# A change to a kernel

A Trainium2 kernel in Tile. Each change is traced through the code before it is run; then its result is given, and at the end why.

## The inputs

From the reference program:

~~~python
kernel_name = 'mk_perceiver_d2_seqx_r4_3895b4'
~~~

The reference program's inputs, by name, type and shape:

~~~text
x: float32 [64, 32, 256]
ctx_1024: float32 [64, 257, 256]
mask_SxS2_ik1: int32 [32, 257]
L0_xattn_Wq: float32 [256, 256]
L0_xattn_bq: float32 [256]
L0_xattn_Wk: float32 [256, 256]
L0_xattn_bk: float32 [256]
L0_xattn_Wv: float32 [256, 256]
L0_xattn_bv: float32 [256]
L0_attn_ln1_g: float32 [256]
L0_attn_ln1_b: float32 [256]
L0_attn_ln2_g: float32 [256]
L0_attn_ln2_b: float32 [256]
L0_attn_time_decay: float32 [256]
L0_attn_time_first: float32 [256]
L0_attn_tm_k: float32 [1, 1, 256]
L0_attn_tm_v: float32 [1, 1, 256]
L0_attn_tm_r: float32 [1, 1, 256]
L0_attn_Wk: float32 [256, 256]
L0_attn_Wv: float32 [256, 256]
L0_attn_Wr: float32 [256, 256]
L0_attn_Wo: float32 [256, 256]
L0_attn_cm_k: float32 [1, 1, 256]
L0_attn_cm_r: float32 [1, 1, 256]
L0_attn_Wck: float32 [1024, 256]
L0_attn_Wcr: float32 [256, 256]
L0_attn_Wcv: float32 [256, 1024]
L0_ffn_Wg: float32 [256, 8]
L0_ffn_We: float32 [8, 256, 256]
L0_ffn_be: float32 [8, 256]
L1_xattn_wq: float32 [256, 256]
L1_xattn_wk: float32 [128, 256]
L1_xattn_wv: float32 [128, 256]
L1_xattn_wo: float32 [256, 256]
L1_xattn_ln_gamma: float32 [256]
L1_xattn_ln_beta: float32 [256]
L1_attn_in_proj_w: float32 [1024, 256]
L1_attn_in_proj_b: float32 [1024]
L1_attn_conv_w: float32 [512, 1, 4]
L1_attn_conv_b: float32 [512]
L1_attn_x_proj_w: float32 [33, 512]
L1_attn_x_proj_b: float32 [33]
L1_attn_A_log: float32 [512, 16]
L1_attn_D: float32 [512]
L1_attn_out_proj_w: float32 [256, 512]
L1_attn_out_proj_b: float32 [256]
L1_attn_ln_gamma: float32 [256]
L1_attn_ln_beta: float32 [256]
L1_ffn_gate_w: float32 [8, 256]
L1_ffn_gate_b: float32 [8]
L1_ffn_rms_w: float32 [8]
L1_ffn_w1: float32 [8, 256, 512]
L1_ffn_b1: float32 [8, 512]
L1_ffn_w2: float32 [8, 512, 256]
L1_ffn_b2: float32 [8, 256]
~~~

## The kernel

This version passes the check below. Parts that the changes do not touch are left out, as marked.

~~~python
from contextlib import ExitStack
import concourse.bass as bass
import concourse.tile as tile
from concourse import mybir
from concourse.masks import make_identity
from concourse._compat import with_exitstack
F32 = mybir.dt.float32
BF16 = mybir.dt.bfloat16
I32 = mybir.dt.int32
AF = mybir.ActivationFunctionType
ALU = mybir.AluOpType
AX = mybir.AxisListType
P = 128
NB, T, S, D = 64, 32, 257, 256
NTOK = NB * T
NT = NTOK // P
NBLK = 4
BT = NTOK // NBLK
NEG = -1.0e9
BIG = -1.0e38
MAGIC = 12582912.0
LN_EPS = 1e-5
RMS_EPS = 1e-6
F32_EPS = 1.1920928955078125e-07
_CHAN = [
# ... lines 26 to 38 left out
NCHAN = _n
class Ctx:
    def after(self, later, earlier):
        self.tc.add_manual_dep(
            later.ins, earlier.ins.name,
            mybir.DependencyInfo(mybir.DependencyClass.NoSync, mybir.DependencyReason.DATA), reason="order",
        )
def _consts(k):
    nc, c = k.nc, k.const
    k.ident = c.tile([P, P], F32, name="ident", tag="ident")
    make_identity(nc, k.ident)
    k.identb = c.tile([P, P], BF16, name="identb", tag="identb")
    nc.vector.tensor_copy(k.identb, k.ident)
    k.ones = c.tile([P, P], F32, name="ones", tag="ones")
    nc.gpsimd.memset(k.ones, 1.0)
    k.bmask = c.tile([P, 4], F32, name="bmask", tag="bmask")
    nc.vector.tensor_reduce(k.bmask, k.ident.rearrange("p (j n) -> p j n", n=32), AX.X, ALU.add)
    k.chan = c.tile([P, NCHAN], F32, name="chan", tag="chan")
    nc.scalar.dma_start(k.chan, k.i["chan"])
def _chan(k, name, j=0):
    at = CHAN_AT[name] + j
    return k.chan[:, at : at + 1]
def _rsqrt(k, out, parts, tag, pool=None, eng=None):
# ... lines 62 to 64 left out
    v, r, t = (pool.tile([P, f], F32, name=f"rs_{q}", tag=f"rs_{q}{tag}")[:n] for q in "vrt")
    at = 0
    for in_, scale, eps in parts:
# ... lines 68 to 70 left out
    for step in range(3):
# ... lines 72 to 75 left out
def _moments(k, tiles, tag, pool=None):
    nc, pool = k.nc, pool or k.small
    mv = pool.tile([P, len(tiles), 2], F32, name="mv", tag=f"mv{tag}")
    for j, t in enumerate(tiles):
        st = pool.tile([P, 6], F32, name="st", tag=f"st{tag}")
        nc.vector.bn_stats(st, t)
        nc.vector.bn_aggr(mv[:, j, :], st)
    return mv
def _stats(k, tiles, tag, pool=None, eng=None):
    mv = _moments(k, tiles, tag, pool)
    rstd = (pool or k.small).tile([P, len(tiles)], F32, name="rstd", tag=f"rstd{tag}")
    _rsqrt(k, rstd, [(mv[:, :, 1], 1.0, LN_EPS)], tag, pool, eng)
    return mv, rstd
def _norm(k, out, x, mv, rstd, j):
    k.nc.vector.tensor_scalar(out, x, mv[:, j, 0:1], rstd[:, j : j + 1], ALU.subtract, ALU.mult)
def _to_channels(k, tiles, evac, new=None):
    for c in range(2):
        ps = new([P, BT], "tps") if new else k.psa.tile([P, BT], F32, name="tps", tag="a")
        for j, t in enumerate(tiles):
            k.nc.tensor.transpose(ps[:, j * P : (j + 1) * P], t[:, c * P : (c + 1) * P], k.ident)
        evac(c, ps)
def _load_w(k, pool, name, nk, n, eng=None):
    t = pool.tile([P, nk, n], F32, name=f"w_{name}", tag=f"w_{name}")
    (eng or k.nc.sync).dma_start(t, k.i[name].rearrange("(k p) n -> p k n", p=P))
    return t
def _stage0(k, pool):
    nc, i = k.nc, k.i
    w, blk, wk, ld = pool("w0", 1), pool("blk0", 1), pool("wk0", 2), pool("ld0", 2)
    sm0 = pool("small0", 3)
    pa, pb = pool("psa0", 2, space=bass.MemoryType.PSUM), pool("psb0", 2, space=bass.MemoryType.PSUM)
    raw = blk.tile([P, 2, 2, D], F32, name="raw0", tag="xT", bufs=3)
# ... lines 107 to 110 left out
    bv = w.tile([P, D], F32, name="bv", tag="bv")
    nc.scalar.dma_start(bv, i["L0_xattn_bv"].partition_broadcast(P))
    off = w.tile([P, S], I32, name="off", tag="off")
# ... lines 114 to 117 left out
    wqk = w.tile([P, 2, D], F32, name="wqk", tag="wqk")
    qkb, qbw, bb = (w.tile([P, n], F32, name=m, tag=m) for m, n in (("qkb", 2), ("qbw", 2), ("bb", 1)))
    for c in range(2):
        r = slice(c * P, (c + 1) * P)
        ps = pa.tile([P, D + 4], F32, name="wqk_ps", tag="a")
        for o in range(2):
            nc.tensor.matmul(ps[:, 0:D], wq[:, o, r], wkk[:, o, :], start=o == 0, stop=o == 1)
        for at, t, v in ((D, wkk, bq), (D + 1, wq, bk)):
# ... lines 126 to 130 left out
    ps = pb.tile([P, 1], F32, name="bb_ps", tag="b")
# ... lines 132 to 134 left out
    neg = w.tile([P, S], F32, name="neg", tag="neg")
    nc.gpsimd.memset(neg, NEG)
    am = w.tile([P, 8, NT], F32, name="am", tag="am")
    ss = w.tile([P, 8, NT], F32, name="ss", tag="ss")
    last = blk.tile([NB, D], F32, name="last", tag="last")
    nc.scalar.dma_start(last, i["ctx"][:, 2 * P, :])
    aml, ssl, dql, scl = (w.tile([NB, 1], F32, name=n, tag=n) for n in ("aml", "ssl", "dql", "scl"))
# ... lines 142 to 147 left out
    def head(b):
# ... lines 149 to 151 left out
        xn = blk.tile([P, 4, D], F32, name="xn", tag="xn")
        for j in range(4):
            _norm(k, xn[:, j, :], xs[j], mv, rstd, j)
        xnT = blk.tile([P, 2, BT], F32, name="xnT", tag="xT", bufs=3)
        _to_channels(
            k, [xn[:, j, :] for j in range(4)], lambda c, ps: nc.scalar.copy(xnT[:, c, :], ps),
            lambda shape, name: pa.tile(shape, F32, name=name, tag="a"),
# ... lines 159 to 161 left out
        qk = blk.tile([P, 2, BT], F32, name="qk", tag="xT", bufs=3)
        for d in range(2):
            ps = pa.tile([P, BT], F32, name="qkps", tag="a")
# ... lines 165 to 167 left out
        qb = sm0.tile([P, 4], F32, name="qb", tag="qb")
        ps = pb.tile([P, 4], F32, name="qbps", tag="b")
# ... lines 170 to 175 left out
        nc.scalar.activation(qb, ps, AF.Identity, bias=bb)
        return qk, qb
    def scales(g, cn):
        for t in range(8):
            junk = wk.tile([P, D], BF16, name="junk", tag="junk", bufs=1)
# ... lines 181 to 183 left out
        sc = sm0.tile([P, 8], F32, name="sc", tag="sc8")
        nc.vector.tensor_scalar(sc, a, 1e-8, None, ALU.max)
        nc.vector.reciprocal(sc, sc)
        scT_ps = pb.tile([8, P], F32, name="scT_ps", tag="b")
        nc.tensor.transpose(scT_ps, sc, k.ident)
        scT = sm0.tile([8, P], F32, name="scT", tag="scT")
# ... lines 190 to 192 left out
        scb = ld.tile([P, 4, S], F32, name="scb", tag="scb", bufs=1)
        nc.sync.dma_start(scb, k.scales[g].partition_broadcast(P))
        return scb
    def quantize(g, cT, scb):
        nc.gpsimd.tensor_tensor(cT, cT, scb.unsqueeze(1).to_broadcast([P, 2, 4, S]), ALU.mult)
        cq = ld.tile([P, 2, 4, S], BF16, name="cq", tag="cq", bufs=1)
        nc.vector.tensor_scalar(cq, cT, MAGIC, MAGIC, ALU.add, ALU.subtract)
        nc.sync.dma_start(k.cq[g], cq)
    def attend(b, j, qk, qb, cT, cn, cl):
        sc = pa.tile([P, S], F32, name="sc", tag="a")
# ... lines 203 to 209 left out
        s = wk.tile([P, S], F32, name="s", tag="s")
        nc.vector.tensor_scalar(s, sc, qb[:, j : j + 1], None, ALU.add)
        nc.vector.copy_predicated(s, off, neg)
        nm = sm0.tile([P, 1], F32, name="nm", tag="nm")
        nc.vector.tensor_reduce(nm, s, AX.X, ALU.max, negate=True)
        sm = sm0.tile([P, 1], F32, name="sm", tag="sm")
        nc.scalar.activation(s, s, AF.Exp, bias=nm, accum_out=sm)
        rs = sm0.tile([P, 1], F32, name="rs", tag="rs")
        nc.vector.reciprocal(rs, sm)
        pl = sm0.tile([P, 4], F32, name="pl", tag="pl", bufs=1)
        nc.gpsimd.tensor_scalar(pl, k.bmask, s[:, 2 * P : 2 * P + 1], None, ALU.mult)
        pt_ps = pb.tile([P, 3, P], F32, name="pt_ps", tag="b")
# ... lines 222 to 224 left out
        pt = wk.tile([P, 3, P], F32, name="pt", tag="pt")
        nc.scalar.copy(pt[:, 0:2, :], pt_ps[:, 0:2, :])
        nc.scalar.copy(pt[0:4, 2, :], pt_ps[0:4, 2, :])
        av_ps = pb.tile([P, D], F32, name="av_ps", tag="b")
# ... lines 229 to 233 left out
        av = wk.tile([P, D], F32, name="av", tag="av")
        nc.scalar.activation(av, av_ps, AF.Copy, scale=rs)
        avT_ps = pb.tile([P, 2, P], F32, name="avT_ps", tag="b")
        for c in range(2):
            nc.tensor.transpose(avT_ps[:, c, :], av[:, c * P : (c + 1) * P], k.ident)
        avT = wk.tile([P, 2, P], F32, name="avT", tag="avT")
        nc.scalar.copy(avT, avT_ps)
        o_ps = pb.tile([P, D], F32, name="o_ps", tag="b")
# ... lines 242 to 245 left out
    def block(b):
        qk, qb = head(b)
        for j in range(4):
            g = 4 * b + j
            cn = ld.tile([P, 4, 2, D], F32, name="cn", tag="cn")
            for e in range(4):
                nc.sync.dma_start(cn[:, e], i["ctx"][4 * g + e, 0 : 2 * P, :].rearrange("(m p) d -> p m d", p=P))
            cT = ld.tile([P, 2, 4, S], F32, name="cT", tag="cT")
            nc.sync.dma_start(cT, i["ctxT"][g])
            cl = ld.tile([4, D], F32, name="cl", tag="cl")
# ... lines 256 to 259 left out
    def steps():
        def of(dq, a, s, tag):
            _rsqrt(k, dq, [(s, 1.0 / D, RMS_EPS)], tag, blk)
            nc.vector.tensor_tensor(dq, dq, a, ALU.mult)
            nc.vector.tensor_scalar(dq, dq, 1e-5, 1.0 / 127.0, ALU.max, ALU.mult)
# ... lines 265 to 269 left out
        dT_ps = pb.tile([P, P], F32, name="dT_ps", tag="b")
        nc.tensor.transpose(dT_ps, cdq, k.ident)
        dT = blk.tile([P, P], F32, name="dT", tag="dT")
# ... lines 273 to 278 left out
def _quant_rows(k, src, floor, ints, am, eng=None):
    nc, n = k.nc, src.shape[1]
    nc.vector.tensor_reduce(am, src, AX.X, ALU.max, apply_absolute_value=True)
    sc = k.small.tile([P, n], F32, name="qsc", tag=f"q_sc{n}")
    nc.vector.tensor_scalar(sc, am, floor, 1.0 / 127.0, ALU.max, ALU.mult)
    nc.vector.reciprocal(sc, sc)
    for t in range(n):
        (eng or nc.vector).tensor_scalar(src[:, t, :], src[:, t, :], sc[:, t : t + 1], MAGIC, ALU.mult, ALU.add)
    nc.vector.tensor_scalar(ints, src, MAGIC, 127.0, ALU.subtract, ALU.min)
def _stage1(k, pool):
    nc, i = k.nc, k.i
    w, u, wk, sm1 = pool("w1", 1), pool("u1", 9), pool("wk1", 1), pool("small1", 2)
# ... lines 291 to 294 left out
    wdec = w.tile([P, 2], F32, name="wdec", tag="wdec")
    at = CHAN_AT["L0_attn_time_decay"]
    nc.scalar.activation(wdec, k.chan[:, at : at + 2], AF.Exp)
    nc.vector.tensor_scalar(wdec, wdec, -1.0, None, ALU.mult)
    at = CHAN_AT["L0_attn_time_first"]
    uw = w.tile([P, 2], F32, name="uw", tag="uw")
    nc.vector.tensor_tensor(uw, wdec, k.chan[:, at : at + 2], ALU.add)
    def padded(name, fill, shape=(16, T + 1)):
        t = w.tile([P, *shape], F32, name=name, tag=name)
        nc.gpsimd.memset(t, fill)
        return t
# ... lines 306 to 314 left out
    def seq(t):
        return t.rearrange("p b t -> p (b t)")
    def new(name):
        return u.tile([P, 16, T], F32, name=name, tag="u")
    def new_p(name):
        return u.tile([P, 16, T + 1], F32, name=name, tag="u")
    def ps(name):
        return pa.tile([P, BT], F32, name=name, tag="a")
    def rows(name):
        return wk.tile([P, 4, D], F32, name=name, tag="rows", bufs=3)
    def shift_mix(names):
        def mix(name):
            return wk.tile([P, 2, 16, T], F32, name=name, tag="mix", bufs=3)
# ... lines 328 to 340 left out
        return outs
    def project(wname, xT, o):
        p = ps("prj")
        for c in range(2):
            nc.tensor.matmul(p, wT[wname][:, c, o * P : (o + 1) * P], xT[:, c, :], start=c == 0, stop=c == 1)
        return p.rearrange("p (b t) -> p b t", t=T)
    def norm_to(xs, mean, scale, g, b):
        def evac(c, p):
            nc.scalar.activation(
                hT[:, c, :, 1:], p.rearrange("p (b t) -> p b t", t=T), AF.Identity,
                bias=_chan(k, b, c), scale=_chan(k, g, c),
            )
        hn = rows("hn")
        for j in range(4):
            nc.vector.tensor_scalar(hn[:, j, :], xs[:, j, :], mean[:, j, :], scale[:, j : j + 1], ALU.subtract, ALU.mult)
        _to_channels(k, [hn[:, j, :] for j in range(4)], evac, lambda shape, name: ps(name))
    def recur(c, xk, xv, xr, rw):
        uc = _chan(k, "L0_attn_time_first", c)
        kc, e1bc, e2bc, e2bvc = kp[c], e1b[c], e2b[c], e2bv[c]
        nc.scalar.copy(kc[:, :, 1:], project("k", xk, c))
        v = new("v")
        nc.scalar.copy(v, project("v", xv, c))
        sr = new("sr")
        nc.scalar.activation(sr, project("r", xr, c), AF.Sigmoid)
        pp = new_p("pp")
        nc.vector.tensor_tensor_scan(seq(pp), seq(wt[c]), seq(kc), BIG, ALU.add, ALU.max)
        q = pp[:, :, 0:T]
        nc.vector.scalar_tensor_tensor(q, kc[:, :, 1:], uc, q, ALU.add, ALU.subtract)
        for t, op, sign in ((e1bc, ALU.max, -1.0), (e2bc, ALU.min, 1.0)):
            nc.vector.tensor_scalar(t[:, :, 1:], q, uw[:, c : c + 1], 0.0, ALU.subtract, op)
            nc.scalar.activation(t[:, :, 1:], t[:, :, 1:], AF.Exp, scale=sign)
        nc.gpsimd.tensor_tensor(e2bvc[:, :, 1:], e2bc[:, :, 1:], v, ALU.mult)
        e1 = new("e1")
        nc.vector.tensor_scalar(e1, q, 0.0, None, ALU.max)
        nc.scalar.activation(e1, e1, AF.Exp, scale=-1.0)
        e2 = q
        nc.vector.tensor_scalar(e2, q, 0.0, None, ALU.min)
        nc.scalar.activation(e2, e2, AF.Exp)
        aa, bb = new_p("aa"), new_p("bb")
        nc.vector.tensor_tensor_scan(seq(bb), seq(e1bc), seq(e2bc), 0.0, ALU.mult, ALU.add)
        nc.vector.tensor_tensor_scan(seq(aa), seq(e1bc), seq(e2bvc), 0.0, ALU.mult, ALU.add)
        num, den = aa[:, :, 0:T], bb[:, :, 0:T]
        nc.gpsimd.tensor_tensor(v, e2, v, ALU.mult)
        nc.vector.tensor_tensor(den, e1, den, ALU.mult)
        nc.vector.tensor_tensor(den, den, e2, ALU.add)
        nc.vector.reciprocal(den, den)
        nc.vector.tensor_tensor(num, e1, num, ALU.mult)
        nc.vector.tensor_tensor(num, num, v, ALU.add)
        nc.gpsimd.tensor_tensor(sr, sr, den, ALU.mult)
        nc.vector.tensor_tensor(rw[:, c].rearrange("p (b t) -> p b t", t=T), num, sr, ALU.mult)
    def block(b):
# ... lines 392 to 394 left out
        r8 = sm1.tile([P, 8], F32, name="r8", tag="r8")
# ... lines 396 to 398 left out
        rw = wk.tile([P, 2, BT], F32, name="rw", tag="rw", bufs=1)
# ... lines 400 to 404 left out
        for j in range(0, 4, 2):
            p = pb.tile([P, 2, D], F32, name="wo", tag="b")
# ... lines 407 to 415 left out
        for j in range(0, 4, 2):
            p = pa.tile([P, 2, D], F32, name="cr", tag="a")
# ... lines 418 to 421 left out
        cvs = [pb.tile([P, 2, D], F32, name="cv", tag="b") for _ in range(2)]
        def up(h):
            p = ps("ck")
            for c in range(2):
                nc.tensor.matmul(p, wck[:, c, h * P : (h + 1) * P], xk[:, c, :], start=c == 0, stop=c == 1)
            kk = wk.tile([P, BT], F32, name="kk", tag="kk", bufs=3)
            nc.scalar.activation(kk, p, AF.Relu)
            nc.gpsimd.tensor_tensor(kk, kk, kk, ALU.mult)
            return kk
# ... lines 431 to 444 left out
def _stage2(k, pool):
    nc, i = k.nc, k.i
    E = 8
    w, wk, sm2 = pool("w2", 1), pool("wk2", 2), pool("small2", 2)
    pa = pool("psa2", 2, space=bass.MemoryType.PSUM)
    wg = _load_w(k, w, "L0_ffn_Wg", 2, E)
    we = w.tile([P, 2, E, D], F32, name="we", tag="we")
    for c in range(2):
        nc.sync.dma_start(we[:, c], i["L0_ffn_We"][:, c * P : (c + 1) * P, :].rearrange("e p d -> p e d"))
    be = w.tile([E, D], F32, name="be", tag="be")
    nc.scalar.dma_start(be, i["L0_ffn_be"])
    before = w.tile([P, E, E], F32, name="before", tag="before")
# ... lines 457 to 459 left out
    def block(b):
        xs = [k.x[b][:, j, :] for j in range(4)]
        mv, rstd = _stats(k, xs, "2", sm2)
        xn = wk.tile([P, 4, D], F32, name="xn", tag="xn", bufs=1)
        for j in range(4):
            _norm(k, xn[:, j, :], xs[j], mv, rstd, j)
        xT = wk.tile([P, 2, BT], F32, name="xT", tag="xT", bufs=1)
        _to_channels(
            k, [xn[:, j, :] for j in range(4)], lambda c, ps: nc.scalar.copy(xT[:, c, :], ps),
            lambda shape, name: pa.tile(shape, F32, name=name, tag="a"),
        )
        lg = pa.tile([P, 4, E], F32, name="lg", tag="a")
# ... lines 472 to 474 left out
        def rows(name):
            return sm2.tile([P, 4], F32, name=name, tag=name)
        def over(t):
            return t.unsqueeze(2).to_broadcast([P, 4, E])
        mx, sm = rows("mx"), rows("sm")
        pr = wk.tile([P, 4, E], F32, name="pr", tag="pr")
# ... lines 481 to 488 left out
        both = wk.tile([P, 4, D], F32, name="both", tag="xn", bufs=1)
# ... lines 490 to 494 left out
        rank = wk.tile([P, 4, E], F32, name="rank", tag="rank", bufs=1)
# ... lines 496 to 501 left out
        gT_ps = pa.tile([P, BT], F32, name="gT_ps", tag="a")
# ... lines 503 to 506 left out
        for j in range(4):
            r = slice(j * P, (j + 1) * P)
            ps = pa.tile([P, D], F32, name="beps", tag="a")
            nc.tensor.matmul(ps, gT[:, r], be, start=True, stop=True)
            nc.vector.tensor_tensor(xs[j], ps, xs[j], ALU.add)
            for e in range(0, E, 2):
                ps = pa.tile([P, 2, D], F32, name="weps", tag="a")
# ... lines 514 to 520 left out
def _weights_quant(k, w, wk):
# ... lines 522 to 524 left out
    for n in ("L1_xattn_wqT", "L1_xattn_wkvT", "L1_xattn_woT"):
        raw[n] = wk.tile([P, 2, D], F32, name=f"raw_{n}", tag=f"raw_{n}", bufs=1)
        nc.sync.dma_start(raw[n], i[n].rearrange("(k p) n -> p k n", p=P))
    sums = wk.tile([P, 4], F32, name="wsums", tag="wsums")
    for j, (_, n, lo, hi) in enumerate(parts):
        nc.vector.tensor_reduce(sums[:, j : j + 1], raw[n][:, :, lo:hi], AX.XY, ALU.add, apply_absolute_value=True)
    tot = k.ps.tile([P, 4], F32, name="wtot", tag="s")
    nc.tensor.matmul(tot, k.ones, sums, start=True, stop=True)
    mw = w.tile([P, 4], F32, name="mw", tag="mw")
    for j, (_, n, lo, hi) in enumerate(parts):
        nc.vector.tensor_scalar(mw[:, j : j + 1], tot[:, j : j + 1], 1.0 / ((hi - lo) * D), 1e-5, ALU.mult, ALU.max)
    sc = wk.tile([P, 4], F32, name="wsc", tag="wsc")
    nc.vector.reciprocal(sc, mw)
    wb = {n: w.tile([P, 2, D], BF16, name=f"b_{n}", tag=f"b_{n}") for n in raw}
    for j, (_, n, lo, hi) in enumerate(parts):
        r = wk.tile([P, 2, D], F32, name="wr", tag="wr")[:, :, 0 : hi - lo]
# ... lines 541 to 544 left out
def _stage3(k, w, tmp):
    nc, i = k.nc, k.i
    wq, wkv, wo, mw = _weights_quant(k, w, tmp)
    gamma = w.tile([P, D], F32, name="gamma3", tag="gamma3")
    beta = w.tile([P, D], F32, name="beta3", tag="beta3")
    nc.scalar.dma_start(gamma, i["L1_xattn_ln_gamma"].partition_broadcast(P))
    nc.scalar.dma_start(beta, i["L1_xattn_ln_beta"].partition_broadcast(P))
    half = w.tile([P, 2], F32, name="half", tag="half")
    nc.vector.tensor_reduce(half, k.ident.rearrange("p (i l d) -> p l i d", l=2, d=16), AX.XY, ALU.add)
    sel = w.tile([P, T], F32, name="sel", tag="sel")
    nc.vector.tensor_reduce(sel, k.ident.rearrange("p (l n g) -> p n l g", l=2, g=2), AX.XY, ALU.add)
    lgm = w.tile([P, 2, 2], F32, name="lgm", tag="lgm")
    nc.vector.tensor_reduce(lgm, k.ident.rearrange("p (l n g) -> p l g n", l=2, g=2), AX.X, ALU.add)
    lgm = lgm.rearrange("p l g -> p (l g)")
    each = w.tile([4, 4, T], F32, name="each", tag="each")
    nc.vector.tensor_copy(each, k.ident[0:4, 0:4].unsqueeze(2).to_broadcast([4, 4, T]))
    qsc = w.tile([P, 1], F32, name="qsc", tag="qsc")
    nc.vector.tensor_tensor(qsc, mw[:, 0:1], mw[:, 1:2], ALU.mult)
    nc.vector.tensor_scalar(qsc, qsc, 0.25 / 127.0, None, ALU.mult)
    osc = w.tile([P, 1], F32, name="osc", tag="osc")
    nc.vector.tensor_scalar(osc, mw[:, 3:4], 1.0 / 127.0, None, ALU.mult)
    def ps(shape, name, dt=F32):
        return k.ps.tile(shape, dt, name=name, tag="s")
    def pk(shape, name, dt=F32):
        return k.psp.tile(shape, dt, name=name, tag="p") if k.lent else ps(shape, name, dt)
    halves, tiles, ends = {}, {}, {}
    def queries(h):
# ... lines 572 to 575 left out
        xn = k.wk3.tile([P, 2, D], F32, name="xn3", tag="xn3")
        minus = k.small.tile([P, 2], F32, name="minus", tag="minus3")
# ... lines 578 to 580 left out
        v.xq = k.wk3.tile([P, 2, D], BF16, name="xq", tag="xq")
        am = k.small.tile([P, 2], F32, name="am", tag="q_am")
        _quant_rows(k, xn, 3.1622776e-11, v.xq, am)
        dq = v.dq = k.small.tile([P, 2], F32, name="dq", tag="dq")
# ... lines 585 to 587 left out
    def step(u, new, old):
        t, e = divmod(2 * u, 4)
        if new:
            if u % 4 == 0:
                if t // 2 not in halves:
                    queries(t // 2)
                halves[t // 2].o4 = k.wk3.tile([P, 2, 4, 2, 2, 16], F32, name="o4", tag="xn3")
# ... lines 595 to 610 left out
    def run(lo, hi, first=False, last=False):
        for u in range(lo, hi):
            step(u, True, not (first and u == lo))
            if u % 4 == 2 and not (last and u + 2 >= hi):
                queries(u // 4 + 1)
        if last:
            step(hi, False, True)
            ends.pop(hi + 1)()
    def finish(xs, o4):
# ... lines 620 to 626 left out
        ss = k.small.tile([P, 2], F32, name="ss", tag="q_ss")
        yq = k.wk3.tile([P, 2, D], BF16, name="yq", tag="yq", bufs=1)
        for f in range(2):
            nc.scalar.activation(yq[:, f, :], y[:, f, :], AF.Square, accum_out=ss[:, f : f + 1])
        am = k.small.tile([P, 2], F32, name="am", tag="q_am2")
        _quant_rows(k, y, 1e-8, yq, am, nc.gpsimd)
        dy = k.small.tile([P, 2], F32, name="dy", tag="dy")
# ... lines 634 to 636 left out
        def out():
            for f in range(2):
                yqT_ps = ps([P, 2, P], "yqT_ps", BF16)
                for c in range(2):
                    nc.tensor.transpose(yqT_ps[:, c, :], yq[:, f, c * P : (c + 1) * P], k.identb)
                yqT = k.wk3.tile([P, 2, P], BF16, name="yqT", tag="xqT")
                nc.scalar.copy(yqT, yqT_ps)
                wo_ps = ps([P, D], "wo_ps")
                for c in range(2):
                    nc.tensor.matmul(wo_ps, yqT[:, c, :], wo[:, c, :], start=c == 0, stop=c == 1)
                nc.vector.scalar_tensor_tensor(xs[f], wo_ps, dy[:, f : f + 1], xs[f], ALU.mult, ALU.add)
        return out
    def attend(g, j, xq, dq, o4):
        a = Ctx()
        cq = k.wk3.tile([P, 2, 4, S], BF16, name="cq3", tag="cq3")
        nc.sync.dma_start(cq, k.cq[g])
        kb = k.wk3.tile([P, 4, S], F32, name="kb", tag="kb", bufs=1)
# ... lines 654 to 657 left out
        xqT = k.wk3.tile([P, 2, P], BF16, name="xqT", tag="xqT")
# ... lines 659 to 662 left out
        q = k.wk3.tile([P, D], F32, name="q", tag="q_ol", bufs=1)
        nc.scalar.activation(q, q_ps, AF.Copy, scale=dq[:, j : j + 1])
# ... lines 665 to 669 left out
        vr = k.wk3.tile([4, P], F32, name="vr", tag="vr")
# ... lines 671 to 673 left out
        klm = k.small.tile([P, 4, 4], F32, name="klm", tag="klm")
# ... lines 675 to 680 left out
        qm = k.wk3.tile([P, 4, 2, T, 2], F32, name="qm", tag="qm", bufs=1)
# ... lines 682 to 686 left out
        nsl = k.small.tile([P, 4, 4], F32, name="nsl", tag="nsl")
        nc.scalar.activation(nsl, sl_ps, AF.Copy, scale=-1.0)
        od = k.wk3.tile([P, 4 * T, 2], F32, name="od", tag="od", bufs=1)
        od4 = od.rearrange("p (e n) g -> p e (n g)", e=4)
        sm = k.small.tile([P, 4, 4], F32, name="sm", tag="sm3")
        nm = k.small.tile([P, 4, 4], F32, name="nm", tag="nm3")
        vs, kTs, ws = {}, {}, {}
        def keys(e):
# ... lines 695 to 697 left out
            kTs[e] = k.wk3.tile([P, 2, 2 * P], F32, name="kT", tag="kT")
# ... lines 699 to 707 left out
            vs[e] = k.wk3.tile([P, 2, 2, P], F32, name="v", tag="v")
# ... lines 709 to 712 left out
        def scores(e, h0):
            hs = range(h0, h0 + 2)
            sc = {h: ps([P, 2, 2 * P], "sc") for h in hs}
            for f in range(2):
                for h in hs:
                    r = slice(32 * h, 32 * h + 32)
                    nc.tensor.matmul(
                        sc[h][:, f, :], qm[r, e + f].rearrange("p l n g -> p (l n g)"), kTs[e][r, f, :],
                        start=True, stop=True,
                    )
            for h in hs:
                nc.vector.tensor_reduce(nm[:, e : e + 2, h], sc[h], AX.X, ALU.max, negate=True)
            n2 = nm[:, e : e + 2, h0 : h0 + 2]
            nc.vector.tensor_tensor(n2, n2, nsl[:, e : e + 2, h0 : h0 + 2], ALU.min)
            w_ = ws[e, h0 // 2] = k.wk3.tile([P, 2, 2, 2 * P], F32, name="p", tag="p", bufs=3)
            for h in hs:
                for f in range(2):
                    nc.scalar.activation(
                        w_[:, f, h - h0, :], sc[h][:, f, :], AF.Exp, bias=nm[:, e + f, h : h + 1],
                        accum_out=sm[:, e + f, h : h + 1],
                    )
        def sums(e):
            if k.idle:
                oT_ps = k.psu.tile([P, 2, 2, 2 * T], F32, name="oT_ps", tag="u")
            else:
                oT_ps = pk([P, 2, 2, 2 * T], "oT_ps")
            for f in range(2):
                pts = []
                for hp in range(2):
                    pt_ps = ps([P, 2, 2, P], "pt_ps")
                    for h in range(2):
                        for m in range(2):
                            nc.tensor.transpose(pt_ps[:, h, m, :], ws[e, hp][:, f, h, m * P : (m + 1) * P], k.ident)
                    pt = k.wk3.tile([P, 2, 2, P], F32, name="pt", tag="pt")
                    nc.scalar.copy(pt, pt_ps)
                    pts.append(pt)
                ob = oT_ps[:, f].rearrange("p l q -> p (l q)")
                for m in range(2):
                    for h in range(4):
                        r = slice(32 * h, 32 * h + 32)
                        nc.tensor.matmul(
                            ob[r], vs[e][:, m, f, r], pts[h // 2][:, h % 2, m, :],
                            start=m == 0, stop=m == 1, skip_group_check=True,
                        )
            o2 = od4[:, e : e + 2]
            nc.scalar.activation(o2, oT_ps[:, :, 0], AF.Copy, scale=half[:, 0:1])
            nc.vector.scalar_tensor_tensor(o2, oT_ps[:, :, 1], half[:, 1:2], o2, ALU.mult, ALU.add)
        def back():
            rp = k.small.tile([P, 2, 4, 4], F32, name="rp", tag="rp3", bufs=1)
            rs, pl = rp[:, 0], rp[:, 1]
            nc.vector.tensor_tensor(pl, nm, nsl, ALU.subtract)
            nc.scalar.activation(pl, pl, AF.Exp)
            nc.vector.tensor_tensor(sm, sm, pl, ALU.add)
            nc.vector.reciprocal(rs, sm)
            nc.vector.tensor_tensor(pl, pl, rs, ALU.mult)
            rsm = k.small.tile([P, 2, 4, 4, 4], F32, name="rsm", tag="rsm", bufs=1)
            nc.vector.tensor_tensor(
                rsm.rearrange("p w e q i -> p (w e) q i"),
                rp.rearrange("p w e i -> p (w e) i").unsqueeze(2).to_broadcast([P, 8, 4, 4]),
                lgm.unsqueeze(1).unsqueeze(3).to_broadcast([P, 8, 4, 4]), ALU.mult,
            )
            rt_ps = ps([P, 2, 16], "rt_ps")
            for e in range(4):
                nc.tensor.matmul(
                    rt_ps[32 * e : 32 * e + 32], sel, rsm[:, :, e].rearrange("p w q i -> p w (q i)"), start=True, stop=True,
                )
            rt = k.small.tile([P, 2, 2, 4, 2], F32, name="rt", tag="rt3", bufs=1)
            nc.scalar.activation(
                rt.rearrange("p w g i l -> p w l g i"), rt_ps.rearrange("p w (l g i) -> p w l g i", l=2, g=2),
                AF.Copy, scale=mw[:, 2:3],
            )
            def over(w_):
                return rt[:, w_].rearrange("p g i l -> p g (i l)").unsqueeze(3).to_broadcast([P, 2, 8, 16])
            po_ps = ps([P, 2, 8, 16], "po_ps")
            for g2 in range(2):
                nc.tensor.transpose(po_ps[:, g2].rearrange("p q d -> p (q d)"), od[:, :, g2], k.ident)
            o = o4[:, j].rearrange("p i l g d -> p g (i l) d")
            nc.vector.tensor_tensor(o, po_ps, over(0), ALU.mult)
            vl_ps = ps([P, 8, 16], "vl_ps")
            nc.tensor.matmul(vl_ps.rearrange("p q d -> p (q d)"), each.rearrange("f e n -> f (e n)"), vr, start=True, stop=True)
            t = k.wk3.tile([P, 2, 8, 16], F32, name="ol", tag="q_ol", bufs=1)
            nc.vector.tensor_tensor(t, vl_ps.unsqueeze(1).to_broadcast([P, 2, 8, 16]), over(1), ALU.mult)
            nc.gpsimd.tensor_tensor(o, o, t, ALU.add)
        a.keys, a.scores, a.sums, a.back = keys, scores, sums, back
        return a
    return run
def _stage4(k, w, wk):
    nc, i = k.nc, k.i
    N, C = 16, 4
    win = _load_w(k, w, "L1_attn_in_projT", 2, 4 * D)
    wx = _load_w(k, w, "L1_attn_x_projT", C, 2 * N + 1)
    wout = _load_w(k, w, "L1_attn_out_projT", C, D)
    bx = w.tile([2 * N + 1, 1], F32, name="bx", tag="bx")
    nc.scalar.dma_start(bx, i["L1_attn_x_proj_b"])
    bout = w.tile([P, D], F32, name="bout", tag="bout")
    nc.scalar.dma_start(bout, i["L1_attn_out_proj_b"].partition_broadcast(P))
    k.b2 = w.tile([8, D], F32, name="b2", tag="b2")
    nc.scalar.dma_start(k.b2, i["L1_ffn_b2"])
    gamma = w.tile([P, D], F32, name="gamma4", tag="gamma4")
    beta = w.tile([P, D], F32, name="beta4", tag="beta4")
    nc.scalar.dma_start(gamma, i["L1_attn_ln_gamma"].partition_broadcast(P))
    nc.scalar.dma_start(beta, i["L1_attn_ln_beta"].partition_broadcast(P))
    A = w.tile([P, C, N], F32, name="A", tag="A")
    nc.scalar.dma_start(A, i["L1_attn_A_log"].rearrange("(c p) n -> p c n", p=P))
    nc.scalar.activation(A, A, AF.Exp)
    nc.vector.tensor_scalar(A, A, -1.0, -1e-18, ALU.mult, ALU.min)
    xpads = []
    for n in range(2):
        xpads.append(w.tile([P, 16, T + 3], F32, name=f"xpad{n}", tag=f"xpad{n}"))
        nc.gpsimd.memset(xpads[n][:, :, 0:3], 0.0)
    def ph(shape, name):
        return k.psh.tile(shape, F32, name=name, tag="h")
    def pp(shape, name):
        return k.psp.tile(shape, F32, name=name, tag="p")
    def tmp(shape, name):
        return wk.tile(shape, F32, name=name, tag="t4", bufs=3)
    def project(v, o, new):
        ps = new([P, BT], "inps")
        for c in range(2):
            nc.tensor.matmul(ps, win[:, c, o * P : (o + 1) * P], v.xT[:, c, :], start=c == 0, stop=c == 1)
        return ps
    def ahead(b):
# ... lines 835 to 837 left out
        v.off = k.small.tile([P, 4], F32, name="off", tag="off4")
        nc.gpsimd.tensor_tensor(v.off, v.mv[:, :, 0], v.rstd, ALU.mult)
        nc.gpsimd.tensor_scalar(v.off, v.off, -1.0, None, ALU.mult)
        x2 = [tmp([P, 2, D], "xn4") for _ in range(2)]
        xn = [x2[j // 2][:, j % 2, :] for j in range(4)]
        for j in range(4):
            _norm(k, xn[j], xs[j], v.mv, v.rstd, j)
        v.xT = wk.tile([P, 2, BT], F32, name="xT4", tag="xT4", bufs=1)
        _to_channels(k, xn, lambda c, ps: nc.scalar.copy(v.xT[:, c, :], ps), pp)
        xc = wk.tile([P, C, 16, T], F32, name="xc", tag="xc")
        for c in range(C):
            xpad = xpads[c % 2]
            nc.scalar.activation(
                xpad[:, :, 3:], project(v, c, pp).rearrange("p (b t) -> p b t", t=T), AF.Identity, bias=_chan(k, "L1_attn_in_proj_b", c)
            )
            nc.scalar.activation(
                xc[:, c], xpad[:, :, 0:T], AF.Identity, bias=_chan(k, "L1_attn_conv_b", c), scale=_chan(k, "conv_w0", c)
            )
            for j in range(1, 4):
                nc.vector.scalar_tensor_tensor(
                    xc[:, c], xpad[:, :, j : j + T], _chan(k, f"conv_w{j}", c), xc[:, c], ALU.mult, ALU.add
                )
        nc.scalar.activation(xc, xc, AF.Silu)
        v.y = xc.rearrange("p c b t -> p c (b t)")
        M = 2 * N + 1
        ssm_ps = pp([M, BT], "ssm_ps")
        for c in range(C):
            nc.tensor.matmul(ssm_ps, wx[:, c, :], v.y[:, c, :], start=c == 0, stop=c == C - 1)
        ssm = tmp([M, BT], "ssm")
        nc.scalar.activation(ssm, ssm_ps, AF.Identity, bias=bx)
        v.rows = k.dram.tile([M, BT], F32, name="rows", tag="rows", bufs=2)
        nc.sync.dma_start(v.rows, ssm)
        dt = v.dt = wk.tile([P, BT], F32, name="dt", tag="dt")
        nc.sync.dma_start(dt, v.rows[2 * N].partition_broadcast(P))
        e_, u_, l_ = (tmp([P, BT], n) for n in ("e_", "u_", "l_"))
        nc.scalar.activation(e_, dt, AF.Abs)
        nc.scalar.activation(e_, e_, AF.Exp, scale=-1.0)
        nc.vector.tensor_scalar(u_, e_, 1.0, None, ALU.add)
        nc.scalar.activation(l_, u_, AF.Ln)
        nc.vector.scalar_tensor_tensor(e_, u_, 1.0, e_, ALU.subtract, ALU.subtract)
        nc.scalar.activation(u_, l_, AF.Exp, scale=-1.0)
        nc.vector.tensor_tensor(e_, e_, u_, ALU.mult)
        nc.vector.tensor_tensor(l_, l_, e_, ALU.subtract)
        nc.vector.scalar_tensor_tensor(dt, dt, 0.0, l_, ALU.max, ALU.add)
        return v
    def gates(v):
        v.zs = wk.tile([P, C, BT], F32, name="zs", tag="zs", bufs=1)
        for c in range(C):
            nc.scalar.activation(v.zs[:, c, :], project(v, C + c, pp), AF.Silu, bias=_chan(k, "L1_attn_in_proj_b", C + c))
    def recur(b, v, mem=None):
        xs = [k.x[b][:, j, :] for j in range(4)]
        dt, y = v.dt, v.y
        if b == NBLK - 1:
            xn = residual(v, xs)
        own, more = (mem, 1) if mem else (wk, 0)
        dtx = wk.tile([P, C, BT], F32, name="dtx", tag="dtx", bufs=1)
        for c2, eng in ((0, nc.vector), (2, nc.gpsimd)):
            yc = y[:, c2 : c2 + 2]
            eng.tensor_tensor(dtx[:, c2 : c2 + 2], yc, dt.unsqueeze(1).to_broadcast([P, 2, BT]), ALU.mult)
        nc.gpsimd.memset(dt.rearrange("p (b t) -> p b t", t=T)[:, :, 0:1], 1e20)
        bc_rows = v.rows[0 : 2 * N].rearrange("(two n) t -> n two t", two=2)
        for n in range(N):
            bc = own.tile([P, 2, BT], F32, name="bc", tag="bc", bufs=2 + more)
            nc.sync.dma_start(bc, bc_rows[n].partition_broadcast(P))
            for c2 in range(0, C, 2):
                g = own.tile([P, 2, BT], F32, name="g", tag="g", bufs=2 + more)
                nc.gpsimd.tensor_tensor(g, dtx[:, c2 : c2 + 2], bc[:, 0:1, :].to_broadcast([P, 2, BT]), ALU.mult)
                hc = own.tile([P, 2, BT], F32, name="hc", tag="hc", bufs=2 + more)
                for c in range(2):
                    h = ph([P, BT], "h")
                    nc.scalar.activation(h, dt, AF.Exp, scale=A[:, c2 + c, n : n + 1])
                    nc.vector.tensor_tensor_scan(h, h, g[:, c, :], 0.0, ALU.mult, ALU.add)
                    nc.vector.tensor_tensor(hc[:, c, :], h, bc[:, 1, :], ALU.mult)
                if n == 0:
                    for c in range(c2, c2 + 2):
                        nc.scalar.activation(y[:, c, :], y[:, c, :], AF.Copy, scale=_chan(k, "L1_attn_D", c))
                nc.gpsimd.tensor_tensor(y[:, c2 : c2 + 2], y[:, c2 : c2 + 2], hc, ALU.add)
        for c2 in range(0, C, 2):
            nc.gpsimd.tensor_tensor(y[:, c2 : c2 + 2], y[:, c2 : c2 + 2], v.zs[:, c2 : c2 + 2], ALU.mult)
        if b == NBLK - 1:
            for j2 in range(0, 4, 2):
                end(v, xs, xn, j2)
            return
        xn = wk.tile([P, 4, D], F32, name="xe4", tag="hc", bufs=2)
        xn = [xn[:, j, :] for j in range(4)]
        for j in range(4):
            nc.scalar.activation(xn[j], xs[j], AF.Identity, bias=v.off[:, j : j + 1], scale=v.rstd[:, j : j + 1])
            nc.gpsimd.tensor_tensor(xn[j], xn[j], bout, ALU.add)
            ps = ph([P, D], "outps")
            for c in range(C):
                nc.tensor.matmul(ps, y[:, c, j * P : (j + 1) * P], wout[:, c, :], start=c == 0, stop=c == C - 1)
            nc.vector.tensor_tensor(xn[j], ps, xn[j], ALU.add)
        mv, rstd = _stats(k, xn, "4b")
        for j in range(4):
            _norm(k, xn[j], xn[j], mv, rstd, j)
            nc.gpsimd.tensor_tensor(xn[j], xn[j], gamma, ALU.mult)
            nc.gpsimd.tensor_tensor(xs[j], xs[j], beta, ALU.add)
            nc.gpsimd.tensor_tensor(xs[j], xs[j], xn[j], ALU.add)
    def residual(v, xs):
        xn = wk.tile([P, 4, D], F32, name="xr4", tag="xT4", bufs=1)
        for j in range(4):
            _norm(k, xn[:, j, :], xs[j], v.mv, v.rstd, j)
            nc.gpsimd.tensor_tensor(xn[:, j, :], xn[:, j, :], bout, ALU.add)
            nc.gpsimd.tensor_tensor(xs[j], xs[j], beta, ALU.add)
        return xn
    def end(v, xs, xn, j2):
# ... lines 944 to 951 left out
        for j in range(2):
            x = xs[j2 + j]
            nc.vector.scalar_tensor_tensor(t[:, j, :], t[:, j, :], mv[:, j, 0:1], gamma, ALU.subtract, ALU.mult)
            nc.vector.scalar_tensor_tensor(x, t[:, j, :], rstd[:, j : j + 1], x, ALU.mult, ALU.add)
    return ahead, gates, recur
def _stage5(k, w, out):
    nc, i = k.nc, k.i
    E, H = 8, 4
    wg = _load_w(k, w, "L1_ffn_gate_wT", 2, E)
    bg = w.tile([P, E], F32, name="bg", tag="bg")
    nc.scalar.dma_start(bg, i["L1_ffn_gate_b"].partition_broadcast(P))
    rms = w.tile([P, E], F32, name="rms", tag="rms")
    nc.scalar.dma_start(rms, i["L1_ffn_rms_w"].partition_broadcast(P))
    w1d = i["L1_ffn_w1"].rearrange("e (c p) h -> e p c h", p=P)
    w2d = i["L1_ffn_w2"].rearrange("e (q p) d -> e p q d", p=P)
    def ps(shape, name, free=False):
        return k.ps.tile(shape, F32, name=name, tag="s") if free else k.psu.tile(shape, F32, name=name, tag="u")
    bs_ps = ps([P, 2], "bs_ps")
    for o in range(2):
        nc.tensor.matmul(bs_ps[:, o : o + 1], k.b2[:, o * P : (o + 1) * P], k.ones[0:E, 0:1], start=True, stop=True)
    b2s = w.tile([P, 2], F32, name="b2s", tag="b2s")
    nc.vector.tensor_copy(b2s, bs_ps)
    def head(b, mem):
# ... lines 975 to 979 left out
        xT = v.xT = mem.tile([P, 2, BT], F32, name="xT5", tag="xT5")
        for j2 in range(0, 4, 2):
            xn = k.wk5.tile([P, 2, D], F32, name="xn5", tag="xn5", bufs=1)
            t_ps = k.psh.tile([P, 2, 2 * P], F32, name="t_ps", tag="h")
            if pairs:
                mv, rstd = _stats(k, xs[j2 : j2 + 2], "5e", k.wk5, nc.vector)
            for j in range(2):
                _norm(k, xn[:, j, :], xs[j2 + j], mv, rstd, j if pairs else j2 + j)
                for c in range(2):
                    nc.tensor.transpose(t_ps[:, c, j * P : (j + 1) * P], xn[:, j, c * P : (c + 1) * P], k.ident)
            nc.scalar.copy(xT[:, :, j2 * P : (j2 + 2) * P], t_ps)
        lg_ps = k.psh.tile([P, 4, E], F32, name="lg_ps", tag="h")
        for j in range(4):
            for c in range(2):
                nc.tensor.matmul(lg_ps[:, j, :], xT[:, c, j * P : (j + 1) * P], wg[:, c, :], start=c == 0, stop=c == 1)
        def rows(name):
            return k.small.tile([P, 4], F32, name=name, tag=name)
        def over(t):
            return t.unsqueeze(2).to_broadcast([P, 4, E])
        lg = k.small.tile([P, 4, E], F32, name="lg", tag="lg", bufs=1)
        sq = k.small.tile([P, 4, E], F32, name="sq", tag="sq", bufs=1)
        nc.vector.tensor_tensor(lg, lg_ps, bg.unsqueeze(1).to_broadcast([P, 4, E]), ALU.add)
        nc.vector.tensor_tensor(sq, lg, lg, ALU.mult)
        ms, mx, gt, gn = rows("ms"), rows("mx"), rows("gt"), rows("gn")
        nc.vector.tensor_reduce(ms, sq, AX.X, ALU.add)
        _rsqrt(k, ms, [(ms, 1.0 / E, F32_EPS)], "5r")
        nc.vector.tensor_tensor(lg, lg, over(ms), ALU.mult)
        nc.vector.tensor_tensor(lg, lg, rms.unsqueeze(1).to_broadcast([P, 4, E]), ALU.mult)
        nc.vector.tensor_reduce(mx, lg, AX.X, ALU.max)
        nc.vector.tensor_tensor(lg, lg, over(mx), ALU.subtract)
        nc.scalar.activation(lg, lg, AF.Exp, scale=2.0)
        nc.vector.tensor_reduce(gt, lg, AX.X, ALU.add)
        nc.vector.reciprocal(gt, gt)
        nc.vector.tensor_scalar(gn, gt, 1e-6, None, ALU.add)
        nc.vector.reciprocal(gn, gn)
# ... lines 1015 to 1017 left out
    def block(b, v):
        xs, xT, gt = v.xs, v.xT, v.gt
        acc = [k.psacc.tile([P, BT], F32, name="acc", tag="acc") for _ in range(2)]
        w1, w2, hid = {}, {}, {}
        for n in range(E * H + H):
            e, q = divmod(n, H)
            if e < E:
                if q == 0:
                    w1[e] = k.wk5.tile([P, 2, H * P], F32, name="w1", tag="w1")
                    w2[e] = k.wk5.tile([P, H, D], F32, name="w2", tag="w2")
                    nc.sync.dma_start(w1[e], w1d[e])
                    nc.sync.dma_start(w2[e], w2d[e])
                    hid[e] = k.wk5.tile([P, H, BT], F32, name="hid", tag="hid")
# ... lines 1031 to 1043 left out
        last = k.wk5.tile([P, 4, BT], F32, name="last", tag="hid")
# ... lines 1045 to 1058 left out
def layers(k, out):
    def opened(es, side):
        def pool(name, bufs, **kw):
            return es.enter_context(k.tc.tile_pool(name=name, bufs=bufs, side=side, reuse_waits="tile", **kw))
        return pool
# ... lines 1064 to 1078 left out
        k.wk3 = opened(right3, "right")("wk3", 2)
# ... lines 1080 to 1088 left out
        k.psh, k.psp, k.psu = pool("psh", 2, **psum), pool("psp", 1, **psum), pool("psu", 1, **psum)
        w4 = pool("w4", 1)
        ahead, gates, recur = _stage4(k, w4, pool("wk4", 2))
        v, at = {}, 8
        def on(n, lent, **kw):
            nonlocal at
            k.lent = lent
            s3(at, at + n, **kw)
            at += n
# ... lines 1098 to 1114 left out
        k.wk5 = pool("wk5", 2)
# ... lines 1116 to 1122 left out
        on(4, True, last=True)
# ... lines 1124 to 1137 left out
def perceiver_kernel(ctx: ExitStack, tc: tile.TileContext, i: dict, out: bass.AP):
# ... lines 1139 to 1141 left out
    k.const = ctx.enter_context(tc.tile_pool(name="const", bufs=1))
    xpool = ctx.enter_context(tc.tile_pool(name="x", bufs=1))
    k.dram = ctx.enter_context(tc.tile_pool(name="dram", bufs=1, space=bass.MemoryType.DRAM))
    k.x = []
    for b in range(NBLK):
        xt = xpool.tile([P, 4, D], F32, name=f"x{b}", tag=f"x{b}")
# ... lines 1148 to 1150 left out
    k.cq = k.dram.tile([NT, P, 2, 4, S], BF16, name="cq", tag="cq")
    k.scales = k.dram.tile([NT, 4, S], F32, name="scales", tag="scales")
    k.steps = k.dram.tile([NT, 4, S], F32, name="steps", tag="steps")
    k.cdq = k.const.tile([P, 8, NT], F32, name="cdq", tag="cdq")
    k.dql = k.const.tile([4, NT], F32, name="dql", tag="dql")
# ... lines 1156 to 1192 left out
def kernel(**inputs):
# ... lines 1194 to 1197 left out
    for name, a in _layouts(inputs).items():
        arrays[f"in_{name}_dram"] = a
        args[name] = nc.dram_tensor(f"in_{name}_dram", a.shape, mybir.dt.from_np(a.dtype), kind="ExternalInput").ap()
    out = nc.dram_tensor("out_0_dram", (NTOK, D), F32, kind="ExternalOutput").ap()
# ... lines 1202 to 1206 left out
~~~

## The check

Each version is built for the chip and then run in the instruction-level simulator with its race detector on. The run must end, and the outputs must be finite and agree with the reference within bounds. A version can fail by a data race, a semaphore race, a deadlock, NaN or inf, wrong values, a read of memory that it has not written, or a refusal by the build. The simulator fills memory that was never written with NaN and refuses most reads of bytes that still belong to an earlier tile. Tile gives a tile its slot at its first write; tiles of one tag take their slots in the order in which the code first writes them, while other ready work may be reordered; a deadlock over slots is found when the kernel is built. The race detector takes semaphore waits and drains, with what follows from them, as order. Queue order serves between TensorE's matmuls and transposes, except in the row-tile case below; on another engine it does not order a compute instruction's write after an earlier compute instruction's read, whatever the distance. It also counts as data races, when nothing orders them, two engines on one PSUM bank and 32-partition quadrant, reads included; two matmuls from different row tiles of one tiling mode into one bank and quadrant; and two Pool instructions in which different Q7 cores both read or both write the same 16 partitions, the cores being counted from each operand's start partition. A wait on an engine's compute instruction covers its earlier compute instructions. Most reads of SBUF or PSUM bytes last written under another tensor's name are refused, padding included.

## Change 1, to the kernel above

~~~diff
--- before.py
+++ after.py
@@ -812,6 +812,8 @@
     beta = w.tile([P, D], F32, name="beta4", tag="beta4")
     nc.scalar.dma_start(gamma, i["L1_attn_ln_gamma"].partition_broadcast(P))
     nc.scalar.dma_start(beta, i["L1_attn_ln_beta"].partition_broadcast(P))
+    bdt = w.tile([P, 1], F32, name="bdt", tag="bdt")
+    nc.scalar.dma_start(bdt, i["L1_attn_x_proj_b"][2 * N].partition_broadcast(P))
     A = w.tile([P, C, N], F32, name="A", tag="A")
     nc.scalar.dma_start(A, i["L1_attn_A_log"].rearrange("(c p) n -> p c n", p=P))
     nc.scalar.activation(A, A, AF.Exp)
@@ -859,31 +861,44 @@
                 )
         nc.scalar.activation(xc, xc, AF.Silu)
         v.y = xc.rearrange("p c b t -> p c (b t)")
-        M = 2 * N + 1
-        ssm_ps = pp([M, BT], "ssm_ps")
+        z_ps = pp([P, 4], "z_ps")
+        for j in range(4):
+            for c in range(C):
+                nc.tensor.matmul(
+                    z_ps[:, j : j + 1], v.y[:, c, j * P : (j + 1) * P], wx[:, c, 2 * N : 2 * N + 1], start=c == 0, stop=c == C - 1
+                )
+        st = tmp([P, 6, 4], "step")
+        z, e_, u_, l_, r_, s_ = (st[:, n, :] for n in range(6))
+        nc.vector.tensor_scalar(z, z_ps, bdt, None, ALU.add)
+        ssm_ps = pp([2 * N, BT], "ssm_ps")
         for c in range(C):
-            nc.tensor.matmul(ssm_ps, wx[:, c, :], v.y[:, c, :], start=c == 0, stop=c == C - 1)
-        ssm = tmp([M, BT], "ssm")
-        nc.scalar.activation(ssm, ssm_ps, AF.Identity, bias=bx)
-        v.rows = k.dram.tile([M, BT], F32, name="rows", tag="rows", bufs=2)
+            nc.tensor.matmul(ssm_ps, wx[:, c, 0 : 2 * N], v.y[:, c, :], start=c == 0, stop=c == C - 1)
+        ssm = tmp([2 * N, BT], "ssm")
+        nc.scalar.activation(ssm, ssm_ps, AF.Identity, bias=bx[0 : 2 * N])
+        v.rows = k.dram.tile([2 * N, BT], F32, name="rows", tag="rows", bufs=2)
         nc.sync.dma_start(v.rows, ssm)
-        dt = v.dt = wk.tile([P, BT], F32, name="dt", tag="dt")
-        nc.sync.dma_start(dt, v.rows[2 * N].partition_broadcast(P))
-        e_, u_, l_ = (tmp([P, BT], n) for n in ("e_", "u_", "l_"))
-        nc.scalar.activation(e_, dt, AF.Abs)
-        nc.scalar.activation(e_, e_, AF.Exp, scale=-1.0)
+        nc.vector.scalar_tensor_tensor(e_, z, -1.0, z, ALU.mult, ALU.min)
+        nc.scalar.activation(e_, e_, AF.Exp)
         nc.vector.tensor_scalar(u_, e_, 1.0, None, ALU.add)
         nc.scalar.activation(l_, u_, AF.Ln)
-        nc.vector.scalar_tensor_tensor(e_, u_, 1.0, e_, ALU.subtract, ALU.subtract)
-        nc.scalar.activation(u_, l_, AF.Exp, scale=-1.0)
-        nc.vector.tensor_tensor(e_, e_, u_, ALU.mult)
-        nc.vector.tensor_tensor(l_, l_, e_, ALU.subtract)
-        nc.vector.scalar_tensor_tensor(dt, dt, 0.0, l_, ALU.max, ALU.add)
+        nc.vector.scalar_tensor_tensor(s_, u_, 1.0, e_, ALU.subtract, ALU.subtract)
+        nc.vector.reciprocal(r_, u_)
+        nc.vector.tensor_tensor(s_, s_, r_, ALU.mult)
+        nc.vector.tensor_tensor(l_, l_, s_, ALU.subtract)
+        nc.vector.scalar_tensor_tensor(z, z, 0.0, l_, ALU.max, ALU.add)
+        diag = tmp([P, 4, P], "diag")
+        nc.vector.tensor_tensor(
+            diag, k.ident.unsqueeze(1).to_broadcast([P, 4, P]), z.unsqueeze(2).to_broadcast([P, 4, P]), ALU.mult
+        )
+        dt_ps = pp([P, BT], "dt_ps")
+        nc.tensor.matmul(dt_ps, k.ones, diag.rearrange("p j q -> p (j q)"), start=True, stop=True)
+        v.dt = wk.tile([P, BT], F32, name="dt", tag="dt")
+        nc.scalar.copy(v.dt, dt_ps)
         return v
     def gates(v):
         v.zs = wk.tile([P, C, BT], F32, name="zs", tag="zs", bufs=1)
         for c in range(C):
-            nc.scalar.activation(v.zs[:, c, :], project(v, C + c, pp), AF.Silu, bias=_chan(k, "L1_attn_in_proj_b", C + c))
+            nc.scalar.activation(v.zs[:, c, :], project(v, C + c, pp), AF.Identity, bias=_chan(k, "L1_attn_in_proj_b", C + c))
     def recur(b, v, mem=None):
         xs = [k.x[b][:, j, :] for j in range(4)]
         dt, y = v.dt, v.y
@@ -912,6 +927,7 @@
                     for c in range(c2, c2 + 2):
                         nc.scalar.activation(y[:, c, :], y[:, c, :], AF.Copy, scale=_chan(k, "L1_attn_D", c))
                 nc.gpsimd.tensor_tensor(y[:, c2 : c2 + 2], y[:, c2 : c2 + 2], hc, ALU.add)
+        nc.scalar.activation(v.zs, v.zs, AF.Silu)
         for c2 in range(0, C, 2):
             nc.gpsimd.tensor_tensor(y[:, c2 : c2 + 2], y[:, c2 : c2 + 2], v.zs[:, c2 : c2 + 2], ALU.mult)
         if b == NBLK - 1:
~~~

### Trace

1. The diff, in its order.
 - `bdt`: a new [P,1] fp32 tile in the bufs=1 pool `w`, loaded by a scalar-queue DMA from element 32 of `L1_attn_x_proj_b`.
 - `z_ps`: a new [P,4] PSUM tile, tag "p" (`psp`, bufs=1), from 16 matmuls; then `st` [P,6,4], tag "t4" (bufs=3), and an add of `bdt`.
 - `ssm_ps`, `ssm`, `v.rows`: 33 rows become 32; bias `bx[0 : 2 * N]`.
 - The DRAM broadcast into `dt` goes. Softplus runs on [P,4] slices; `e_`, `u_`, `l_` stop being t4 tiles.
 - `diag` [P,4,P] (t4), `dt_ps` [P,BT] (tag "p"), and a ScalarE copy into `v.dt`.
 - `gates` stores Identity instead of Silu; `recur` applies Silu in place to `v.zs` after the n loop.

2. `bdt`. Does the source have the right shape? `nc.scalar.dma_start(bx, i["L1_attn_x_proj_b"])` fills a [33,1] tile, which fits a (33,1) array; `_layouts` is left out. Index 32 then leaves one element, and `partition_broadcast(P)` gives [128,1], as `v.rows[2 * N].partition_broadcast(P)` gave [128,512] from a row. Index 32 is the last of 33, in bounds. The whole [P,1] is written before its only reader, the add. Growth is 4 bytes a partition before padding, so no space sum is worth forming.

3. The z matmuls. Stationary `v.y[:, c, j*P:(j+1)*P]` is [128 channels, 128 tokens]; moving `wx[:, c, 32:33]` is [128,1]; the output is [128,1] in column j. So z_ps[q,j] is the delta row for token 128j+q. First trip j=0, c=0 has start; c=3 stops. j=1, c=0 starts again and clears the bank's bits: does that spoil column 0? The Trainium skill's PSUM page says a first_mm clears bits over the whole 2 KiB bank, not the data, and it harms only a group still open. Column 0 closed at c=3, and the loop keeps each group contiguous, through j=3. Four finished columns keep their sums. Contraction is 128 throughout, so no row tiles arise.

4. The add `tensor_scalar(z, z_ps, bdt, None, ALU.add)`: one PSUM tensor input on VectorE, a [P,1] fp32 pointer scalar, SBUF output. These operands are legal, and all four columns of z_ps are written.

5. PSUM slot "p", one bank. The order of first writes in one call is conv projections, z_ps, ssm_ps, dt_ps. ssm_ps needs z_ps released, and its only reader is the add, which waits on nothing later. dt_ps needs ssm_ps released, by the ACT Identity, which in turn needs the `ssm` slot. The chain is acyclic provided t4 yields slots. VectorE reading z_ps while PE writes ssm_ps into that bank is prevented by the release. Stage 3's `pk` also uses this tag when `k.lent`; its tiles come wholly before or after in code order, and `ahead` contains no call into stage 3 in its printed lines.

6. t4 with three slots: two `xn4`, then step, ssm, diag. Suppose slots 0 and 1 hold xn4 and slot 2 step. ssm needs an xn4 slot; those are read only by the transposes, earlier. diag needs another: the second xn4, also done, or ssm after its DMA. step stays alive until diag is computed, and only three tiles are needed at once. In the following call the first xn4 can wait for step or ssm, both finite. Sizes: xn4 is 2·256·4 = 2048 bytes, ssm 512·4 = 2048, diag 4·128·4 = 2048, step 96. The slot size is unchanged.

7. Is any slice of `st` read before it is written? z by the add; e_ by `scalar_tensor_tensor(e_, z, -1.0, z, ALU.mult, ALU.min)`; u_ from e_; l_ by Ln; s_ by `(u_ - 1) - e_`; r_ by reciprocal; then s_, l_ and z in place. Every read follows a write under the same tile's name. Tile supplies the waits between ACT and VectorE and on each engine's own chain.

8. The values. e = exp(min(-z,z)) = exp(-|z|), what Abs then Exp(scale=-1) gave. u = 1+e lies in (1,2], so Ln and reciprocal are finite. The old factor exp(-ln u) is 1/u; now `r_` is 1/u directly. l − ((u−1)−e)/u is the same log1p correction, and max(z,0)+l is softplus. For z=0: e=1, u=2, l=0.693, s=0, result 0.693. For z=−30 the result is about e^−30 and finite.

9. The broadcast. diag[p,j,q] = ident[p,q]·z[p,j]; the matmul with all-ones gives dt_ps[m,128j+q] = Σp diag = z[q,j]. First column 0 is token 0; column 300 has j=2, q=44, token 300; the last is j=3, q=127, token 511. Each output partition holds the same row, as the DMA broadcast did. The off-diagonal products are zeros times finite z. N=512 fp32 fills one bank exactly. `k.ones` is fully memset and `k.ident` made by `make_identity`; `diag` is entirely written by one VectorE instruction with both SBUF inputs starting at partition 0.

10. `v.dt`: the copy writes all [P,512] before `recur` reads it for dtx and later memsets t=0 to 1e20. Its tag has two slots in wk4. Could dt_ps sit in the sole "p" slot waiting for a dt slot that an earlier recur holds, while that recur needs "p"? Printed recur uses `ph`; `end` is left out. But `xc`, also two slots, has its first write earlier in the same `ahead` and is held as `y` until recur's later reads, so ahead already waits there for that recur's last use of y, which follows its uses of dt in the printed n loop. No added cycle appears.

11. rows. `ssm` [32,512] is filled from ssm_ps with bias bx rows 0..31; the DMA fills all of `v.rows` [32,512]. `bc_rows = v.rows[0 : 2 * N]` splits into n=0..15 with two=0,1: the highest row is 31, in bounds. Row 32 was read only by the removed DMA, whose wait went with it; the new dt no longer depends on DRAM. `bx[32]` is loaded and unread, harmless.

12. zs. `gates` writes all four chunks as z+bias, by Identity. In recur `nc.scalar.activation(v.zs, v.zs, AF.Silu)` covers all C·BT = 2048 elements in SBUF, below the 64K free-dimension limit the Trainium skill's ScalarE page gives. The multiplies for c2=0 and 2 follow in code and Tile orders Pool behind ACT. For b=3 the Silu precedes the `end` calls too. Each `recur` applies it once to a zs written by its `gates`; the next gates waits on those Pool readers as before. Exact in-place operation keeps the pattern identical on both sides. The result equals the old Silu(z+bias). The order of `gates` and `recur` in `layers` is left out, but recur already needed `v.zs`.

13. Weighing. No printed line yields a fault. The riskiest new access is dt_ps in the one-bank tag "p", along with the diag chain that feeds it; the in-order release of z_ps and ssm_ps, and the early release of both xn4 tiles, close it. What remains uncertain is the unseen `layers` and the exact layout of `L1_attn_x_proj_b`. The forecast is that the version passes.

Verdict before the run: it passes the check (chance of passing: 88 in 100).

### Result

The version passed the check. It also gave the right result on a Trainium2 chip.

## Why change 1 passed

A near version deadlocked:

~~~text
DeadlockException: Deadlock detected!
Tile kb_5539 (needed by I-5540, InstDMACopy from kernel.py::654) is waiting for a slot of tag 'kb' (without tag= or offset=, a tile's tag is its name) of pool 'wk3' (bufs=1); all of that tag's slots are held by kb_5181.
Tile cq3_5831 (needed by I-5832, InstDMACopy from kernel.py::652) is waiting for a slot of tag 'cq3' (without tag= or offset=, a tile's tag is its name) of pool 'wk3' (bufs=2); all of that tag's slots are held by cq3_5179, cq3_5537.
Tile ssm_ps_5094 (needed by I-5095, InstMatmult from kernel.py::872) is waiting for a slot of tag 'p' of pool 'psp' (bufs=1); all of that tag's slots are held by z_ps_5077.
[cut]
~~~

From that version to this one:

~~~diff
--- before.py
+++ after.py
@@ -868,4 +868,7 @@
                     z_ps[:, j : j + 1], v.y[:, c, j * P : (j + 1) * P], wx[:, c, 2 * N : 2 * N + 1], start=c == 0, stop=c == C - 1
                 )
+        st = tmp([P, 6, 4], "step")
+        z, e_, u_, l_, r_, s_ = (st[:, n, :] for n in range(6))
+        nc.vector.tensor_scalar(z, z_ps, bdt, None, ALU.add)
         ssm_ps = pp([2 * N, BT], "ssm_ps")
         for c in range(C):
@@ -875,7 +878,4 @@
         v.rows = k.dram.tile([2 * N, BT], F32, name="rows", tag="rows", bufs=2)
         nc.sync.dma_start(v.rows, ssm)
-        st = tmp([P, 6, 4], "step")
-        z, e_, u_, l_, r_, s_ = (st[:, n, :] for n in range(6))
-        nc.vector.tensor_scalar(z, z_ps, bdt, None, ALU.add)
         nc.vector.scalar_tensor_tensor(e_, z, -1.0, z, ALU.mult, ALU.min)
         nc.scalar.activation(e_, e_, AF.Exp)
~~~

The easiest place to break was tag "p" of pool `psp`, with one slot. `pp([2 * N, BT], "ssm_ps")` cannot get it until `z_ps` is released, and the only reader of `z_ps` is `nc.vector.tensor_scalar(z, z_ps, bdt, None, ALU.add)`. That add makes the first write to `st`, a tile of tag "t4".

Here `st` and the add stand before `ssm_ps` and `ssm`. The add needs `z_ps`, `bdt` and a free t4 slot. Then `ssm_ps` follows, `ssm` evacuates it, and `dt_ps` takes the slot.

The near version put `st` and the add after `ssm`. Its message says that ssm_ps_5094, needed by I-5095, waits for tag 'p', held by z_ps_5077. The rest of the cycle comes from the code and the stated Tile rule that tiles of one tag are first written in code order: the add must write `st` behind `ssm`; `ssm` is written from `ssm_ps`; `ssm_ps` waits for `z_ps`; `z_ps` waits for the add. The printed part of the message does not name t4, so that link is likely rather than shown. The waits of kb_5539 and cq3_5831 in stage 3 are likely consequences.

The values also hold: `diag` summed by `k.ones` puts each token's step on all 128 partitions.

The trace in hindsight. Steps 5 and 6 decided it: "its only reader is the add, which waits on nothing later", and t4 is ordered xn4, xn4, step, ssm, diag, so `st` comes before `ssm`.

Step 5 is false in "The order of first writes in one call is conv projections, z_ps, ssm_ps, dt_ps": `_to_channels(..., pp)` first takes two "tps" tiles, then come four projections, then those three, nine in all. Step 8 is false in "lies in (1,2]": in fp32 its own z=−30 rounds u to exactly 1; the interval is [1,2], and the result stands. Step 11 is false in "no longer depends on DRAM": `bdt` is loaded from there.

Steps 2, 10 and 12 leaned on the left-out `_layouts`, `end` and `layers`; the pass settles those doubts for this version.

To carry over. When a change adds a tile to a one-slot PSUM tag, check that its last reader can run before the tag's next tile is first written, including the place of that reader's own output in the order of its tag.
